# Tensor-engine warm-up matmuls at kernel start: the PSUM bank, width and count they use

A Trainium2 kernel in raw Bass, reviewed for correctness before it was run.

## The reference

~~~python
import numpy as np
import jax
import jax.numpy as jnp
def _softmax(x, axis=-1):
    return jax.nn.softmax(x, axis=axis)
def _gelu(x):
    return jax.nn.gelu(x, approximate=True)
def _silu(x):
    return jax.nn.silu(x)
def _sigmoid(x):
    return jax.nn.sigmoid(x)
def _layernorm(x, axis=-1, eps=1e-05):
    m = jnp.mean(x, axis=axis, keepdims=True)
    v = jnp.var(x, axis=axis, keepdims=True)
    return (x - m) / jnp.sqrt(v + eps)
def _scatter_add(tgt, idx, src, axis=0):
    return tgt.at[idx].add(src)
def _segment_sum(src, seg, n):
    return jax.ops.segment_sum(src, seg, n)
kernel_name = 'mk_vit_tower_postln_d1_tok_img1024_r4_00a3bc'
def setup_inputs(seed: int=0):
    np.random.seed(seed)
    _w = jnp.asarray
    def _rec_inputs():
        import jax
        import jax.numpy as jnp
        _rk = jax.random.key(seed)
        x = -0.00016672 + 0.999947 * jax.random.normal(jax.random.fold_in(_rk, 1), (64, 3, 96, 96), jnp.float32)
        return x
    x = _rec_inputs()
    def _L0_tok_setup():
        import jax, jax.numpy as jnp
        import numpy as np
        IMG = 96
        PATCH = 16
        C_IN = 3
        EMBED = 256
        NPH = IMG // PATCH
        NUM_PATCHES = NPH * NPH
        PATCH_DIM = PATCH * PATCH * C_IN
        key = jax.random.key(seed)
        k_x, k_w, k_b, k_cls, k_pos = jax.random.split(key, 5)
        x = jax.random.normal(k_x, (64, C_IN, IMG, IMG), dtype=jnp.float32)
        W = jax.random.normal(k_w, (EMBED, PATCH_DIM), dtype=jnp.float32) * (1.0 / np.sqrt(PATCH_DIM))
        b = jax.random.normal(k_b, (EMBED,), dtype=jnp.float32) * 0.01
        cls_token = jax.random.normal(k_cls, (1, 1, EMBED), dtype=jnp.float32) * 0.02
        pos_embed = jax.random.normal(k_pos, (1, NUM_PATCHES + 1, EMBED), dtype=jnp.float32) * 0.02
        return {'x': x, 'W': W, 'b': b, 'cls_token': cls_token, 'pos_embed': pos_embed}
    _L0_tok_all = _L0_tok_setup()
    _L0_tok_in = {k: v for k, v in _L0_tok_all.items() if k in ('W', 'b', 'cls_token', 'pos_embed')}
    del _L0_tok_all
    def _L0_attn_setup():
        import jax, jax.numpy as jnp
        import numpy as np
        HEADS = 16
        DIM_HEAD = 64
        T_MAX = DIM_HEAD
        def _cope(q, sim, pos_emb):
            G = jax.nn.sigmoid(sim)
            P = jnp.flip(jnp.cumsum(jnp.flip(G, axis=-1), axis=-1), axis=-1)
            P = jnp.minimum(P, T_MAX - 1)
            P_floor = jnp.floor(P)
            P_ceil_i = jnp.ceil(P).astype(jnp.int32)
            P_floor_i = P_floor.astype(jnp.int32)
            E = jnp.einsum('bnc,ct->bnt', q, pos_emb)
            E_ceil = jnp.take_along_axis(E, P_ceil_i, axis=-1)
            E_floor = jnp.take_along_axis(E, P_floor_i, axis=-1)
            w = P - P_floor
            return w * E_ceil + (1.0 - w) * E_floor
        key = jax.random.key(seed)
        ks = jax.random.split(key, 6)
        B, N, D = (1, 512, 256)
        inner = HEADS * DIM_HEAD
        return {'x': jax.random.normal(ks[0], (B, N, D), dtype=jnp.float32), 'Wq': jax.random.normal(ks[1], (D, inner), dtype=jnp.float32) * 0.02, 'Wkv': jax.random.normal(ks[2], (D, 2 * inner), dtype=jnp.float32) * 0.02, 'Wout': jax.random.normal(ks[3], (inner, D), dtype=jnp.float32) * 0.02, 'b_out': jnp.zeros((D,), dtype=jnp.float32), 'pos_emb': jax.random.normal(ks[4], (DIM_HEAD, T_MAX), dtype=jnp.float32) * 0.02}
    _L0_attn_all = _L0_attn_setup()
    _L0_attn_in = {k: v for k, v in _L0_attn_all.items() if k in ('Wq', 'Wkv', 'Wout', 'b_out', 'pos_emb')}
    del _L0_attn_all
    def _L0_ffn_setup():
        import jax, jax.numpy as jnp
        import numpy as np
        TOP_K = 2
        key = jax.random.key(seed)
        ks = jax.random.split(key, 8)
        B, S, H, F, E = (1, 256, 256, 256, 8)
        Fs = 2 * F
        s = lambda k, shape, scale: jax.random.normal(k, shape, dtype=jnp.float32) * scale
        return {'x': s(ks[0], (B, S, H), 1.0), 'router_w': s(ks[1], (H, E), 0.02), 'gate_w': s(ks[2], (E, H, F), 0.02), 'up_w': s(ks[3], (E, H, F), 0.02), 'down_w': s(ks[4], (E, F, H), 0.02), 'shared_gate_w': s(ks[5], (H, Fs), 0.02), 'shared_up_w': s(ks[6], (H, Fs), 0.02), 'shared_down_w': s(ks[7], (Fs, H), 0.02)}
    _L0_ffn_all = _L0_ffn_setup()
    _L0_ffn_in = {k: v for k, v in _L0_ffn_all.items() if k in ('router_w', 'gate_w', 'up_w', 'down_w', 'shared_gate_w', 'shared_up_w', 'shared_down_w')}
    del _L0_ffn_all
    return {'x': x, 'L0_tok_W': _L0_tok_in['W'], 'L0_tok_b': _L0_tok_in['b'], 'L0_tok_cls_token': _L0_tok_in['cls_token'], 'L0_tok_pos_embed': _L0_tok_in['pos_embed'], 'L0_attn_Wq': _L0_attn_in['Wq'], 'L0_attn_Wkv': _L0_attn_in['Wkv'], 'L0_attn_Wout': _L0_attn_in['Wout'], 'L0_attn_b_out': _L0_attn_in['b_out'], 'L0_attn_pos_emb': _L0_attn_in['pos_emb'], 'L0_ffn_router_w': _L0_ffn_in['router_w'], 'L0_ffn_gate_w': _L0_ffn_in['gate_w'], 'L0_ffn_up_w': _L0_ffn_in['up_w'], 'L0_ffn_down_w': _L0_ffn_in['down_w'], 'L0_ffn_shared_gate_w': _L0_ffn_in['shared_gate_w'], 'L0_ffn_shared_up_w': _L0_ffn_in['shared_up_w'], 'L0_ffn_shared_down_w': _L0_ffn_in['shared_down_w']}
def reference(x, L0_tok_W, L0_tok_b, L0_tok_cls_token, L0_tok_pos_embed, L0_attn_Wq, L0_attn_Wkv, L0_attn_Wout, L0_attn_b_out, L0_attn_pos_emb, L0_ffn_router_w, L0_ffn_gate_w, L0_ffn_up_w, L0_ffn_down_w, L0_ffn_shared_gate_w, L0_ffn_shared_up_w, L0_ffn_shared_down_w):
    import jax
    import jax.numpy as jnp
    def _L0_tok_ref(x, W, b, cls_token, pos_embed):
        import jax, jax.numpy as jnp
        import numpy as np
        IMG = 96
        PATCH = 16
        C_IN = 3
        EMBED = 256
        NPH = IMG // PATCH
        NUM_PATCHES = NPH * NPH
        PATCH_DIM = PATCH * PATCH * C_IN
        B, C, H, Wd = x.shape
        nph, npw = (H // PATCH, Wd // PATCH)
        patches = x.reshape(B, C, nph, PATCH, npw, PATCH)
        patches = patches.transpose(0, 2, 4, 1, 3, 5)
        patches = patches.reshape(B, nph * npw, C * PATCH * PATCH)
        proj = jnp.einsum('bnd,ed->bne', patches, W) + b
        cls = jnp.broadcast_to(cls_token, (B, 1, cls_token.shape[-1]))
        out = jnp.concatenate([cls, proj], axis=1) + pos_embed
        return out
    def _L0_attn_ref(x, Wq, Wkv, Wout, b_out, pos_emb):
        import jax, jax.numpy as jnp
        import numpy as np
        HEADS = 16
        DIM_HEAD = 64
        T_MAX = DIM_HEAD
        def _cope(q, sim, pos_emb):
            G = jax.nn.sigmoid(sim)
            P = jnp.flip(jnp.cumsum(jnp.flip(G, axis=-1), axis=-1), axis=-1)
            P = jnp.minimum(P, T_MAX - 1)
            P_floor = jnp.floor(P)
            P_ceil_i = jnp.ceil(P).astype(jnp.int32)
            P_floor_i = P_floor.astype(jnp.int32)
            E = jnp.einsum('bnc,ct->bnt', q, pos_emb)
            E_ceil = jnp.take_along_axis(E, P_ceil_i, axis=-1)
            E_floor = jnp.take_along_axis(E, P_floor_i, axis=-1)
            w = P - P_floor
            return w * E_ceil + (1.0 - w) * E_floor
        B, N, D = x.shape
        h, d = (HEADS, DIM_HEAD)
        scale = d ** (-0.5)
        q = x @ Wq
        kv = x @ Wkv
        k, v = jnp.split(kv, 2, axis=-1)
        def to_heads(t):
            return t.reshape(B, N, h, d).transpose(0, 2, 1, 3).reshape(B * h, N, d)
        q, k, v = (to_heads(q), to_heads(k), to_heads(v))
        sim = jnp.einsum('bid,bjd->bij', q, k) * scale
        sim = sim + _cope(q, sim, pos_emb)
        attn = jax.nn.softmax(sim, axis=-1)
        out = jnp.einsum('bij,bjd->bid', attn, v)
        out = out.reshape(B, h, N, d).transpose(0, 2, 1, 3).reshape(B, N, h * d)
        return out @ Wout + b_out
    def _L0_ffn_ref(x, router_w, gate_w, up_w, down_w, shared_gate_w, shared_up_w, shared_down_w):
        import jax, jax.numpy as jnp
        import numpy as np
        TOP_K = 2
        B, S, H = x.shape
        N = B * S
        xf = x.reshape(N, H)
        scores = jax.nn.softmax(xf @ router_w, axis=-1)
        topk_scores, topk_idx = jax.lax.top_k(scores, TOP_K)
        E = scores.shape[-1]
        combine = jnp.zeros((N, E), dtype=x.dtype).at[jnp.arange(N)[:, None], topk_idx].add(topk_scores)
        g = jnp.einsum('nh,ehf->enf', xf, gate_w)
        u = jnp.einsum('nh,ehf->enf', xf, up_w)
        y = jnp.einsum('enf,efh->enh', jax.nn.silu(g) * u, down_w)
        routed = jnp.einsum('enh,ne->nh', y, combine)
        shared = jax.nn.silu(xf @ shared_gate_w) * (xf @ shared_up_w) @ shared_down_w
        return (shared + routed).reshape(B, S, H)
    h = _L0_tok_ref(x, L0_tok_W, L0_tok_b, L0_tok_cls_token, L0_tok_pos_embed)
    h = _layernorm(h + _L0_attn_ref(h, L0_attn_Wq, L0_attn_Wkv, L0_attn_Wout, L0_attn_b_out, L0_attn_pos_emb), axis=-1)
    h = _layernorm(h + _L0_ffn_ref(h, L0_ffn_router_w, L0_ffn_gate_w, L0_ffn_up_w, L0_ffn_down_w, L0_ffn_shared_gate_w, L0_ffn_shared_up_w, L0_ffn_shared_down_w), axis=-1)
    return h
_drawn_inputs = setup_inputs
def setup_inputs(seed=0):
    import zlib
    import numpy as np
    out = dict(_drawn_inputs(seed))
    spreads = {'L0_attn_b_out': (0.0, 0.1)}
    factors = {'L0_tok_b': 5.267,
     'L0_attn_Wq': 8.0,
     'L0_attn_pos_emb': 8.0,
     'L0_ffn_router_w': 8.0,
     'L0_ffn_gate_w': 8.0,
     'L0_ffn_up_w': 8.0,
     'L0_ffn_down_w': 8.0,
     'L0_ffn_shared_gate_w': 8.0,
     'L0_ffn_shared_up_w': 8.0,
     'L0_ffn_shared_down_w': 8.0}
    for name, (base, spread) in spreads.items():
        noise = np.random.default_rng([zlib.crc32(name.encode()), seed]).standard_normal(out[name].shape)
        drawn = base * np.exp(spread * noise) if base else spread * noise
        out[name] = jnp.asarray(drawn.astype(out[name].dtype))
    for name, factor in factors.items():
        out[name] = (out[name] * factor).astype(out[name].dtype)
    return out
~~~

## The kernel before

This version read memory that it had not written, or went out of bounds:

~~~text
RuntimeError: Attempt to read data for psum tensor ps_S (id: 1) accessed memory that's partially uninitialized
~~~

Parts that the change does not touch are left out, as marked.

~~~python
from contextlib import ExitStack
import concourse.bass as bass
from concourse import mybir
ALU = mybir.AluOpType
ACT = mybir.ActivationFunctionType
F32 = mybir.dt.float32
I16 = mybir.dt.int16
I32 = mybir.dt.int32
U32 = mybir.dt.uint32
AX_X = mybir.AxisListType.X
def vit_tower(nc, x, tok_w, tok_b, cls_token, pos_embed, wq, wkv, wout, b_out, cope_emb,
              router_w, gate_w, up_w, down_w, sh_gate_w, sh_up_w, sh_down_w, out):
    P = 128
    IMGS, CH, SIDE, _ = x.shape
    EMB, PD = tok_w.shape
    TOK = pos_embed.shape[1]
    PATCH = 16
    NPH = SIDE // PATCH
    KE = EMB // P
    KP = PD // P
    INNER = wq.shape[1]
    DH = cope_emb.shape[0]
    HEADS = INNER // DH
    FT = INNER // P
    NEXP, _, FF = gate_w.shape
    SH = sh_gate_w.shape[1] // FF
    FC = SH * KE
    TOPK = 2
    TPG = 3
    ROWS = TPG * TOK
    G = -(-IMGS // TPG)
    G2 = G // 2
    LAST = IMGS - (G - 1) * TPG
    XR = 2 * TPG * CH * NPH
    NPAT = 2 * TPG * NPH * NPH
    COLS = 2 * ROWS
    FEW = (TPG + LAST) * TOK
    SL = TOK + 2
    KW = ROWS + SL
    BH = 3
    SLOTS_H = 6 * BH
    SCALE = float(DH) ** -0.5
    RNE = 12582912.0
    RNE_EVEN = 25165824.0
    EPS = 1e-5
    SHIFTS = [32, 16, 8, 4, 2]
    REAL = IMGS * TOK
    CAP = -(-REAL // P) * P
    NT = (TOPK * REAL - NEXP) // P + NEXP
    SLOTS = NEXP * CAP + NT * P
    AT_ONCE = 7
    NTX = NT + AT_ONCE - 4
    assert NT % 4 == 0 and NEXP == 8 and SLOTS % P == 0 and G % 2 == 0 and G2 > 4
    assert TOK + 1 < 64 and FF == 256 and EMB == 256 and ROWS <= P and XR <= P
    PER = 2
    CHUNK = PER * P
    chunks = [(row, P, PER) for row in range(0, REAL - CHUNK + 1, CHUNK)]
    chunks.append((REAL - REAL % CHUNK, REAL % CHUNK, 1))
    NCH = len(chunks)
    NROW = PER * (NCH - 1) + 1
    FULL = NCH - 3
    FIRST = PER * FULL
    TAIL = chunks[-1][1]
    assert TAIL == 64 and FIRST == 14
    with ExitStack() as ctx:
        def sb(name, shape, dt=F32):
            return ctx.enter_context(nc.sbuf_tensor(name, shape, dt))
        def sem(name):
            return ctx.enter_context(nc.semaphore(name))
# ... lines 70 to 86 left out
        earlier_than = sb("earlier_than", [P, P])
        ones = sb("ones", [P, P])
        x_flat = down_sb[:].rearrange("p x k e -> p (x k e)")
        x_sb = x_flat[:XR, :PATCH * SIDE]
# ... lines 91 to 101 left out
        simS = sb("simS", [P, 2, SLOTS_H, TOK])
        gate = sb("gate", [P, HEADS, SL])
        u = sb("u", [P, HEADS, SL])
        dE = sb("dE", [P, HEADS, SL], I16)
# ... lines 106 to 128 left out
        rec_places = (places(wkv_sb, "p k n -> p (k n)", PER * EMB) + places(wq_sb, "p k n -> p (k n)", PER * EMB))
        h1T_places = (places(tokT, "p c e -> p (c e)", KE * CHUNK) + rec_places[NCH:]
                      + places(patT, "p c n -> p (c n)", KE * CHUNK) + places(kT, "p f a r -> p (f a r)", KE * CHUNK)
                      + places(qT, "p f r -> p (f r)", KE * CHUNK))
        y_places = (places(gu_sb, "p x k j f -> p (x k j f)", TOPK * PER * EMB)
                    + places(down_sb, "p x k e -> p (x k e)", TOPK * PER * EMB))
# ... lines 135 to 138 left out
        def h1T(c, wide=False):
            _, parts, per = chunks[c]
            width = P if wide else per * parts
            return h1T_places[c][:, :KE * CHUNK].rearrange("p (k w) -> p k w", k=KE)[:, :, :width]
        def y_of(c):
            _, parts, per = chunks[c]
            return y_places[c][:parts, :TOPK * per * EMB].rearrange("p (j n e) -> p j n e", j=TOPK, n=per)
        hidS = v_sb[:].rearrange("p b (f w) -> p b f w", f=FC)
        thS = ex[:].rearrange("p h a -> p (h a)")[:, :2 * CHUNK].rearrange("p (i w) -> p i w", i=2)
        sgS = nb[:].rearrange("p h a -> p (h a)")[:, :2 * CHUNK].rearrange("p (i w) -> p i w", i=2)
        def inside(t, flat_as, *shapes):
            flat, at, views = t[:].rearrange(flat_as), 0, []
# ... lines 151 to 191 left out
        YB = 4
        y_sb = spare[:, 4 * P:4 * P + YB * EMB].rearrange("p (i e) -> p i e", i=YB)
        xg = attn[:].rearrange("p h b j -> p (h b j)")[:, :4 * EMB].rearrange("p (b e) -> p b e", b=4)
        thg = gate[:].rearrange("p h a -> p (h a)")[:, :2 * FF].rearrange("p (i f) -> p i f", i=2)
        sg = u[:].rearrange("p h a -> p (h a)")[:, :2 * FF].rearrange("p (i f) -> p i f", i=2)
        hid = q[:].rearrange("p h a -> p (h a)")[:, :2 * FF].rearrange("p (i f) -> p i f", i=2)
# ... lines 198 to 205 left out
        h_d = nc.dram_tensor("h_d", [G2, P, KE * COLS], F32, kind="Internal").ap()
        h1_d = nc.dram_tensor("h1_d", [REAL, EMB], F32, kind="Internal").ap()
        ids_d = nc.dram_tensor("ids_d", [SLOTS, 1], U32, kind="Internal").ap()
        y_d = nc.dram_tensor("y_d", [TOPK * REAL, EMB], F32, kind="Internal").ap()
        S = ctx.enter_context(nc.psum_tensor("ps_S", [P, 6, 512], F32))
        E = S[:, 4:6]
        X = ctx.enter_context(nc.psum_tensor("ps_X", [P, 2, 512], F32))
# ... lines 213 to 317 left out
        DVE_ATTN = 14
        DVE_SOFT = 3
        DVE_NORM = 4
        N_CONSTS = 21
# ... lines 322 to 343 left out
        IN_TURN = (0, 2, 1, 3)
# ... lines 345 to 353 left out
        BEFORE = 6
        N_TABLES = 7
# ... lines 356 to 359 left out
        LATER = range(so_far, NROW)
        ROUTED = X[:, 1]
# ... lines 362 to 464 left out
        N_W_FFN = 16 * (2 + 2 * KE)
        N_W_EXP = 16 * 3 * KE
        @block.gpsimd
        def _(pool):
            nc.gpsimd.memset(gate[:], 0.0).then_inc(zeroed, 1)
            nc.gpsimd.memset(scan_keep[:], 1.0).then_inc(consts, 1)
            nc.gpsimd.memset(ident[:], 1.0).then_inc(consts, 1)
            nc.gpsimd.memset(own_f[:], 1.0).then_inc(consts, 1)
            nc.gpsimd.memset(neg_half[:], -0.5).then_inc(consts, 1)
            nc.gpsimd.memset(ones[:], 1.0).then_inc(consts, 1)
            nc.gpsimd.memset(earlier_than[:], 1.0).then_inc(consts, 1)
            nc.gpsimd.memset(no_ids[:], TOPK * REAL).then_inc(consts, 1)
            for keep in keeps:
                nc.gpsimd.memset(keep[:], 1.0).then_inc(consts, 1)
            for table, pattern, start, row in (
                    (low_first[:], [[-1, NEXP]], NEXP, 0), (slot0[:], [[CAP, NEXP]], 0, 0),
                    (tile_no[:], [[1, NTX]], 0, 0), (tile_p[:], [[0, 1]], 0, 1),
                    (ids_f[:, :, :NROW - 1], [[REAL, TOPK], [CHUNK, NCH - 1], [1, PER]], 0, PER),
                    (ids_f[:, :, NROW - 1:], [[REAL, TOPK], [0, 1]], chunks[-1][0], 1)):
                nc.gpsimd.iota(table, pattern=pattern, base=start, channel_multiplier=row,
# ... lines 485 to 568 left out
            for c, (_, parts, per) in enumerate(chunks):
# ... lines 570 to 576 left out
                nc.gpsimd.tensor_tensor(shift2[:parts, c, :per], neg_mean[:parts, c, :per], rsc2[:parts, c, :per],
                                        ALU.mult).then_inc(shift_ready, 1)
        @block.tensor
        def _(pe):
            patch_banks = [S[:, 1], S[:, 2], S[:, 0]]
            q_banks = [S[:, 3], S[:, 0], S[:, 4], S[:, 5]]
            k_banks = [X[:, 0], S[:, 4], S[:, 5], S[:, 4]]
            def patches(p):
                pe.wait_ge(xp_ready, p + 1)
                apart(pe)
                for j, bank in enumerate(patch_banks):
                    for i in range(4):
                        half, c = divmod(4 * j + i, NPH)
                        mm = nc.tensor.transpose(bank[:, i * XR:(i + 1) * XR], xp_sb[:, c, P * half:P * half + P],
                                                 ident[:XR, :XR])
                    mm.then_inc(xt_done, 1)
            def embed(p):
                pe.wait_ge(xt_sb, p * 3 + 3)
                pt = patT[:, :, :].rearrange("p (h c) (b k r) -> p h c b k r", h=2, b=2 * TPG, k=CH)
                for m in range(KE):
                    for k in range(KP):
                        mm = nc.tensor.matmul(embedded(p, m), tokT[:, k, m * P:(m + 1) * P],
                                              pt[:, k % 2, :, :, k // 2, :], start=(k == 0), stop=(k == KP - 1))
                    mm.then_inc(emb_done, 1)
            def by_pair(bank, w, s, n):
                for i in range(2):
                    c = (2 * s + i) * P
                    for k in range(KE):
                        mm = nc.tensor.matmul(bank[:, i * COLS:i * COLS + n * TOK], w[:, k, c:c + P],
                                              hT[:, k, :n], start=(k == 0), stop=(k == KE - 1))
                return mm
            def queries(p, ahead):
                pe.wait_ge(hT_ready, p * KE + KE)
                if first(p):
                    pe.wait_ge(w_q, 16)
                for s in range(4):
                    if next_first(p):
                        if s == 2:
                            pe.wait_ge(k_sb, p * 4 + 4)
                        by_pair(q_banks[s], wq_sb, s, images(p)).then_inc(q_done, 1)
                        continue
                    if s == 1 and ahead:
                        pe.wait_ge(xt_sb, p * 3 + 6)
                    if s >= 2 and not first(p):
                        pe.wait_ge(ot_sb, p * 4 + s - 5)
                    by_pair(q_banks[s], wq_sb, s, images(p)).then_inc(q_done, 1)
            def keys(p):
                pe.wait_ge(hT_ready, p * KE + KE)
                if first(p):
                    pe.wait_ge(w_k, 16)
                for s in range(4):
                    if s == 1 and not first(p):
                        pe.wait_ge(sim_sb, p * 4)
                        pe.wait_ge(table_sb, p * 2)
                    if s == 3:
                        pe.wait_ge(k_sb, p * 4 + 2)
                    by_pair(k_banks[s], wkv_sb, s, images(p)).then_inc(k_done, 1)
            def score(p, a):
                r = rows_of(p * 2 + a)
                if a == 0:
                    pe.wait_ge(k_sb, p * 4 + 4)
                for f in range(FT):
                    if a == 0 and f % 3 == 0:
                        pe.wait_ge(q_sb, p * 4 + 2 + f // 3)
                    if a == 1 and first(p):
                        if f == 0:
                            pe.wait_ge(sim_sb, 2)
                            pe.wait_ge(table_sb, 1)
                    elif a == 1 and f in (3, 6):
                        pe.wait_ge(ot_sb, p * 4 + f // 3 - 2)
                    for odd in range(2):
                        part = slice(odd * DH, odd * DH + DH)
                        bank, col = score_at(f, odd)
                        mm = nc.tensor.matmul(S[:r, bank, col:col + KW], qT[part, f, a * ROWS:a * ROWS + r],
                                              kT[part, f, a], start=True, stop=True)
                mm.then_inc(sim_done, 1)
            def values(p, a, s):
                r = rows_of(p * 2 + a)
                if first(p) and a == 0 and s == 0:
                    pe.wait_ge(w_v, 16)
                if a == 1:
                    pe.wait_ge(v_ready, p * 4 + 1 + s)
                elif s == 1 and not first(p):
                    pe.wait_ge(h1_ready, p * 2)
                for k in range(KE):
                    mm = nc.tensor.matmul(X[:r, 1 - s], hT[:, k].rearrange("p b t -> p (b t)")[:, a * ROWS:a * ROWS + r],
                                          wkv_sb[:, k, INNER + 512 * s:INNER + 512 * s + 512],
                                          start=(k == 0), stop=(k == KE - 1))
                mm.then_inc(v_done, 1)
            def turn_weights(g, ahead):
                r = rows_of(g)
                if ahead:
                    pe.wait_ge(sim_sb, g * 2 + 4)
                    pe.wait_ge(table_sb, g + 2)
                for j, s in enumerate(IN_TURN):
                    pe.wait_ge(attn_ready, g * 4 + j + 1)
                    bank, at = turned_at(g, j)
                    for i in range(4):
                        own = attn[:r, 4 * s + i] if r == ROWS else attn[:r, 4 * s + i, 0]
                        mm = nc.tensor.transpose(S[:r, bank, at + i * r:at + i * r + r], own, ident[:r, :r])
                    mm.then_inc(at_done, 1)
            def outputs(g, a):
                r = rows_of(g)
                for half in range(2):
                    pe.wait_ge(at_sb, g * 4 + 2 * half + 2)
                    for f in range(4 * half, 4 * half + 4):
                        for odd in range(2):
                            h = 2 * f + odd
                            mm = nc.tensor.matmul(S[odd * DH:odd * DH + DH, 4 + half, f % 4 * ROWS:f % 4 * ROWS + r],
                                                  v_sb[:r, a, h * DH:h * DH + DH], attnT[:r, odd * FT + f, :r],
                                                  start=True, stop=True)
                    mm.then_inc(o_done, 1)
            def residual(p, bank):
                pe.wait_ge(ot_sb, p * 4 + 4)
                w = images(p) * TOK
                for m in range(KE):
                    for f in range(FT):
                        mm = nc.tensor.matmul(bank[:, m * COLS:m * COLS + w], wout_sb[:, f, m * P:(m + 1) * P],
                                              oT[:, f, :w], start=(f == 0), stop=(f == FT - 1))
                mm.then_inc(res_done, 1)
            def by_tokens(p, bank):
                pe.wait_ge(res_ready, p * KE + KE)
                for a in range(2):
                    r = rows_of(p * 2 + a)
                    for m in range(KE):
                        mm = nc.tensor.transpose(bank[:r, a * EMB + m * P:a * EMB + (m + 1) * P],
                                                 resT[:, m, a * ROWS:a * ROWS + r], ident[:])
                mm.then_inc(tok_done, 1)
            def turn(c):
                _, parts, per = chunks[c]
                pe.wait_ge(rec_in[c], 16)
                if c == 0:
                    pe.wait_ge(v_ready, 2 * G)
                elif c == 1:
                    pe.wait_ge(sim_sb, 2 * G)
                    pe.wait_ge(table_sb, G)
                elif c < FULL:
                    pe.wait_ge(h1t_sb, c - 1)
                elif c == FULL:
                    pe.wait_ge(h1_ready, 2 * G2)
                elif c == FULL + 1:
                    pe.wait_ge(rlg_ready, 1)
                else:
                    pe.wait_ge(h1t_sb, c - 1)
                bank = turned_in(c)
                for k in range(KE):
                    for n in range(per):
                        at = k * CHUNK + n * P
                        mm = nc.tensor.transpose(bank[:, at:at + parts], rec(c)[:, n, k * P:(k + 1) * P],
                                                 ident[:parts, :parts])
                mm.then_inc(h1t_done, 1)
            def route(c):
                pe.wait_ge(h1t_sb, c + 1)
                if c == 0:
                    pe.wait_ge(w_ffn, N_W_FFN)
                if c == FULL:
                    pe.wait_ge(ot_sb, 2 * G)
                if c == NCH - 1:
                    pe.wait_ge(tail_zeroed, 1)
                for n in range(chunks[c][2]):
                    at = (PER * c + n) * NEXP
                    for k in range(KE):
                        mm = nc.tensor.matmul(logits_in(c)[:, at:at + NEXP], h1T(c, True)[:, k] if c == NCH - 1
                                              else h1T(c)[:, k, n * P:(n + 1) * P], rw_sb[:, k, :],
                                              start=(k == 0), stop=(k == KE - 1))
                mm.then_inc(rout_done, 1)
            def shared_part(c, f, j):
                w = chunks[c][1] * chunks[c][2]
                for k in range(KE):
                    lo = f % KE * P
                    mm = nc.tensor.matmul(S[:, f % 2, j * CHUNK:j * CHUNK + w],
                                          sgu_sb[:, f // KE, k, j, lo:lo + P], h1T(c)[:, k],
                                          start=(k == 0), stop=(k == KE - 1))
                if j == 1:
                    mm.then_inc(sh_gu, 1)
            def shared_hidden(c, f0=0, f1=FC):
                pe.wait_ge(h1t_sb, c + 1)
                for f in range(f0, f1):
                    pe.wait_ge(sh_hid, c * FC + f - 1)
                    for j in range(2):
                        shared_part(c, f, j)
            def pair(p, ahead, ahead2):
                if not next_first(p):
                    queries(p, ahead)
                score(p, 0)
                for s in range(2):
                    values(p, 0, s)
                values(p, 1, 0)
                if not first(p):
                    turn_weights(p * 2 - 1, True)
                values(p, 1, 1)
                if not first(p):
                    outputs(p * 2 - 1, 1)
                score(p, 1)
                if ahead:
                    pe.wait_ge(v_ready, p * 4 + 4)
                    embed(p + 1)
                if not first(p):
                    pe.wait_ge(v_ready, p * 4 + 3)
                    residual(p - 1, X[:, 1])
                if ahead:
                    keys(p + 1)
                else:
                    for c in range(FULL):
                        turn(c)
                if first(p):
                    queries(1, True)
                    pe.wait_ge(q_sb, 4 + 2)
                turn_weights(p * 2, True)
                if not first(p):
                    if ahead:
                        pe.wait_ge(k_sb, p * 4 + 5)
                    else:
                        pe.wait_ge(h1t_sb, FULL)
                    by_tokens(p - 1, X[:, 0])
                if first(p):
                    pe.wait_ge(q_sb, 4 + 4)
                elif ahead:
                    pe.wait_ge(k_sb, p * 4 + 8)
                else:
                    pe.wait_ge(h1t_sb, FULL - 1)
                outputs(p * 2, 0)
                if ahead2:
                    patches(p + 2)
                if not ahead:
                    pe.wait_ge(at_sb, 4 * (G - 1))
                    for c in range(FULL):
                        route(c)
                        if c % 2 == 0:
                            shared_part(0, c // 4, c // 2 % 2)
            def warm(n):
                for _ in range(n):
                    nc.tensor.matmul(S[:, 3, :CHUNK], ones[:, :], gate[:, :7].rearrange("p h t -> p (h t)")[:, :CHUNK],
                                     start=True, stop=True)
            def turn_tok(s):
                pe.wait_ge(w_tok[s], 16)
                for j in range(2):
                    for m in range(KE):
                        mm = nc.tensor.transpose(S[:, 3 + s, j * EMB + m * P:j * EMB + m * P + P],
                                                 w_nat[:, m, (2 * s + j) * P:(2 * s + j + 1) * P], ident[:])
                mm.then_inc(setup_t, 1)
            def embed_part(s):
                pe.wait_ge(setup_sb, s + 1)
                pt = patT[:, :, :].rearrange("p (h c) (b k r) -> p h c b k r", h=2, b=2 * TPG, k=CH)
                for m in range(KE):
                    for k in (2 * s, 2 * s + 1):
                        mm = nc.tensor.matmul(X[:, m, :NPAT], tokT[:, k, m * P:(m + 1) * P],
                                              pt[:, k % 2, :, :, k // 2, :], start=(k == 0), stop=(k == KP - 1))
                    if s == 2:
                        mm.then_inc(emb_done, 1)
            pe.wait_ge(consts, 5)
            pe.wait_ge(zeroed, 1)
            warm(6)
            pe.wait_ge(consts, N_CONSTS)
            pe.wait_ge(w_small, 64)
            n = TOK + 3
            for m in range(KE):
                mm = nc.tensor.transpose(X[:, 1, m * n:(m + 1) * n], pe_nat[:, m * P:(m + 1) * P], ident[:n, :n])
            mm.then_inc(setup_t, 1)
            warm(1)
            pe.wait_ge(xp_other, 1)
            patches(0)
            turn_tok(0)
            turn_tok(1)
            pe.wait_ge(pos_sb, 1)
            pe.wait_ge(xt_sb, 3)
            embed_part(0)
            turn_tok(2)
            embed_part(1)
            embed_part(2)
            pe.wait_ge(tables, N_TABLES)
            pe.wait_ge(zeroed, 1)
            keys(0)
            patches(1)
            pe.wait_ge(w_o, 16)
            pair(0, True, True)
            pair(1, True, True)
            with pe.Fori(2, G2 - 2) as p:
                pair(p, True, True)
            pair(G2 - 2, True, False)
            pair(G2 - 1, False, False)
            def rank(b, t0, t1):
                pe.wait_ge(chosen_ready, b + 1)
                picks = chosen[:, t0:t1].rearrange("p t e -> p (t e)")
                n = (t1 - t0) * NEXP
                nc.tensor.matmul(E[:, 1, :n], earlier_than[:, :], picks, start=True, stop=True)
                nc.tensor.matmul(E[:, 1, 256:256 + n], ones[:, :], picks, start=True, stop=True
                                 ).then_inc(rank_done, 1)
            def shared_out(c):
                _, parts, per = chunks[c]
                pe.wait_ge(sh_hid, c * FC + FC)
                if c == 0:
                    pe.wait_ge(h1_ready, 2 * G2 + 2)
                else:
                    pe.wait_ge(sh_rec, c)
                for n in range(per):
                    for f in range(FC):
                        mm = nc.tensor.matmul(S[:parts, 2 + n, :EMB], hidS[:, c % 2, f, n * P:n * P + parts],
                                              sdown_sb[:, f], start=(f == 0), stop=(f == FC - 1))
                mm.then_inc(sh_down, 1)
            turn_weights(G - 1, False)
            outputs(G - 1, 1)
            residual(G2 - 1, S[:, 2])
            by_tokens(G2 - 1, S[:, 3])
            rank(0, 0, FIRST)
            shared_hidden(0, 2, FC)
            shared_hidden(1)
            turn(FULL)
            route(FULL)
            shared_out(0)
            for c in range(FULL + 1, NCH):
                turn(c)
                route(c)
            shared_hidden(2)
            shared_out(1)
            rank(1, FIRST, NROW)
            for c in range(3, BEFORE - 1):
                shared_hidden(c)
                shared_out(c - 1)
            shared_hidden(BEFORE - 1)
            pe.wait_ge(lists_num, 1)
            nc.tensor.transpose(E[:, 1, :NT], lists_f[:NT, :], ident[:NT, :NT]).then_inc(lists_t, 1)
            shared_out(BEFORE - 2)
            shared_out(BEFORE - 1)
            def transpose_x(t, turn, b):
                pe.wait_ge(tile_x[b], turn * 16 + 16)
                for k in range(KE):
                    mm = nc.tensor.transpose(X[:, b % 2, k * P:(k + 1) * P], xg[:, b, k * P:(k + 1) * P], ident[:])
                mm.then_inc(tile_xt, 1)
            def experts(four):
                named = nc.tensor.value_load(tile_experts[0:1, bass.ds(four, 1)], min_val=0,
                                             max_val=NEXP ** AT_ONCE - 1)
                of = []
                for n in range(4):
                    of.append(nc.tensor.snap(named >> (3 * n) & (NEXP - 1)))
                return of
            def gate_up_tile(t, i):
                pe.wait_ge(tile_xt_sb, t + 1)
                pe.wait_ge(tile_held, t + 1)
                for j in range(2):
                    for f in range(KE):
                        for k in range(KE):
                            mm = nc.tensor.matmul(S[:, i, j * FF + f * P:j * FF + f * P + P],
                                                  held[:, i, k, j, f * P:f * P + P], xgT[:, i, k],
                                                  start=(k == 0), stop=(k == KE - 1))
                mm.then_inc(tile_gu, 1)
            def tile(turn, b, ahead, e):
                t, i = turn * 4 + b, b % 2
                if ahead >= 3:
                    transpose_x(t + 3, turn + (b + 3) // 4, (b + 3) % 4)
                pe.wait_ge(tile_hid, t + 1)
                if ahead >= 2:
                    gate_up_tile(t + 2, i)
                for k in range(KE):
                    mm = nc.tensor.matmul(E[:, i, :EMB], hid[:, i, k * P:(k + 1) * P],
                                          down_sb[:, bass.ds(e, 1), k].rearrange("p o f -> p (o f)"),
                                          start=(k == 0), stop=(k == KE - 1))
                mm.then_inc(tile_y, 1)
            pe.wait_ge(w_exp, N_W_EXP)
            pe.wait_ge(tiles_named, 1)
            pe.wait_ge(ids_ready, 2)
            pe.wait_ge(sh_hid, BEFORE * FC)
            pe.wait_ge(sh_rec, BEFORE)
            transpose_x(0, 0, 0)
            transpose_x(1, 0, 1)
            gate_up_tile(0, 0)
            transpose_x(2, 0, 2)
            gate_up_tile(1, 1)
            with pe.Fori(0, NT // 4 - 1) as four:
                of = experts(four)
                for b in range(4):
                    tile(four, b, 3, of[b])
            of = experts(NT // 4 - 1)
            for b in range(4):
                tile(NT // 4 - 1, b, min(3, 3 - b), of[b])
            pe.wait_ge(tile_hid, NT)
            for c in range(BEFORE, NCH):
                shared_hidden(c)
                if c > BEFORE:
                    shared_out(c - 1)
            shared_out(NCH - 1)
        @block.scalar
        def _(act):
            patch_banks = [S[:, 1], S[:, 2], S[:, 0]]
            q_banks = [S[:, 3], S[:, 0], S[:, 4], S[:, 5]]
            k_banks = [X[:, 0], S[:, 4], S[:, 5], S[:, 4]]
            def patches(p):
                for j, bank in enumerate(patch_banks):
                    act.wait_ge(xt_done, p * 3 + j + 1)
                    nc.scalar.copy(patT[:, 4 * j:4 * j + 4], bank[:, :4 * XR].rearrange("p (c n) -> p c n", n=XR)
                                   ).then_inc(xt_sb, 1)
            def queries(p, s):
                act.wait_ge(q_done, p * 4 + s + 1)
                w = images(p) * TOK
                nc.scalar.copy(qT[:, 2 * s:2 * s + 2, :w],
                               q_banks[s][:, :2 * COLS].rearrange("p (f r) -> p f r", f=2)[:, :, :w]).then_inc(q_sb, 1)
            def keys(p, s):
                act.wait_ge(k_done, p * 4 + s + 1)
                nc.scalar.copy(kT[:, 2 * s:2 * s + 2, :, :ROWS],
                               k_banks[s][:, :2 * COLS].rearrange("p (f a r) -> p f a r", f=2, a=2)).then_inc(k_sb, 1)
            def own(g, a, b, p0, p1, signal):
                nc.scalar.copy(own_place(a, p0, p1), own_scores(b, p0, p1)).then_inc(signal, 1)
            def score(p, a, step):
                g = p * 2 + a
                if step == 0:
                    act.wait_ge(sim_done, g + 1)
                    if a == 0 and not first(p):
                        act.wait_ge(table_sb, g + 1)
                    if not first(p):
                        act.wait_ge(logits, g - 1)
                    if rows_of(g) < ROWS:
                        nc.scalar.copy(own_place(a, 0, TOK), own_scores(0, 0, TOK)).then_inc(sim_sb, 2)
                        return
                    own(g, a, 1, 32, 64, sim_part)
                    own(g, a, 2, 64, ROWS, sim_part)
                    own(g, a, 0, 0, 32, sim_part)
                elif rows_of(g) == ROWS:
                    act.wait_ge(sim_part, g * 3 + 2)
                    own(g, a, 0, 32, TOK, sim_sb)
                    own(g, a, 1, 64, 2 * TOK, sim_sb)
            def tables_out(p, a):
                g = p * 2 + a
                r = rows_of(g)
                if not first(p):
                    act.wait_ge(table_read, g - 1)
                nc.scalar.copy(table[:r, a].rearrange("p (k h) t -> p k h t", h=BH),
                               S[:r, :, :BH * KW].rearrange("p k (h c) -> p k h c", h=BH)[:, :, :, ROWS:]
                               ).then_inc(table_sb, 1)
            def gates(p, a):
                g = p * 2 + a
                act.wait_ge(sim_sb, g * 2 + 2)
                r = rows_of(g)
                nc.scalar.activation(by_side(th, r), by_side(simS[:, a], r), ACT.Tanh, scale=0.5 * SCALE).then_inc(tanh_sb, 1)
                act.wait_ge(tanh_sb, g + 1)
                nc.scalar.activation(gate[:r, :, 1:1 + TOK], th[:r], ACT.Copy, bias=0.5, scale=-0.5
                                     ).then_inc(gate_ready, 1)
            def distance(g):
                act.wait_ge(q_ready, g + 1)
                r = rows_of(g)
                nc.scalar.activation(qpos[:r], q[:r, :, 1:1 + TOK], ACT.Relu, scale=2.0 ** 30).then_inc(q_split, 1)
                nc.scalar.activation(qabs[:r], q[:r, :, 1:1 + TOK], ACT.Abs).then_inc(q_split, 1)
            def values(p, a, s):
                act.wait_ge(v_done, p * 4 + 2 * a + s + 1)
                r = rows_of(p * 2 + a)
                nc.scalar.copy(v_sb[:r, a, 512 * s:512 * s + 512], X[:r, 1 - s]
                               ).then_inc(v_ready, 1)
            def weights(g, j0=0, j1=4):
                r = rows_of(g)
                for j in range(j0, j1):
                    s = IN_TURN[j]
                    bank, at = turned_at(g, j)
                    act.wait_ge(at_done, g * 4 + (j + 1 if r == ROWS else j // 2 * 2 + 2))
                    nc.scalar.copy(attnT[:r, 4 * s:4 * s + 4, :r],
# ... lines 1030 to 1217 left out
        def _(dve):
# ... lines 1219 to 1229 left out
            A = Steps(dve_attn, DVE_ATTN)
            N = Steps(dve_soft, DVE_SOFT)
            M = Steps(dve_norm, DVE_NORM)
            V = nc.vector
# ... lines 1234 to 1248 left out
            def cope(g, a, part):
                r = rows_of(g)
                near, looked = by_side(table[:, a], r), by_side(nb, r)
                if part == 1:
                    dve.wait_ge(gate_ready, g + 1)
                    A.did(V.tensor_tensor_scan(flat(u, r)[:, ::-1], flat(scan_keep, r)[:, ::-1],
                                               flat(gate, r)[:, ::-1], 0.0, ALU.mult, ALU.add))
                if part == 2:
                    A.settle(g)
# ... lines 1258 to 1405 left out
            R = Steps(dve_rout, 0)
            def choose(b, c0, c1, t0, t1):
                T = t1 - t0
# ... lines 1409 to 1445 left out
            def slots(b, t0, t1):
                T = t1 - t0
# ... lines 1448 to 1477 left out
            H = Steps(dve_shared, 0)
            def shared(c, f):
# ... lines 1480 to 1485 left out
                H.settle(0)
                V.scalar_tensor_tensor(hidS[:, c % 2, f, :w], sgS[:, i, :w], 0.5, S[:, i, CHUNK:CHUNK + w],
                                       ALU.mult, ALU.mult).then_inc(sh_hid, 1)
            def shared_sum(c):
# ... lines 1490 to 1492 left out
            W = Steps(dve_tab, 0)
# ... lines 1494 to 1588 left out
            L = Steps(dve_last, 0)
# ... lines 1590 to 1614 left out
_INS = ['x', 'L0_tok_W', 'L0_tok_b', 'L0_tok_cls_token', 'L0_tok_pos_embed', 'L0_attn_Wq', 'L0_attn_Wkv',
        'L0_attn_Wout', 'L0_attn_b_out', 'L0_attn_pos_emb', 'L0_ffn_router_w', 'L0_ffn_gate_w', 'L0_ffn_up_w',
        'L0_ffn_down_w', 'L0_ffn_shared_gate_w', 'L0_ffn_shared_up_w', 'L0_ffn_shared_down_w']
_OUTS = [((64, 37, 256), 'float32')]
def kernel(**inputs):
# ... lines 1620 to 1625 left out
    for name in _INS:
        a = _np.ascontiguousarray(inputs[name])
        arrays[f"in_{name}_dram"] = a
        args.append(nc.dram_tensor(f"in_{name}_dram", a.shape, _mybir.dt.from_np(a.dtype), kind="ExternalInput").ap())
    for i, (shape, dtype) in enumerate(_OUTS):
        dt = _mybir.dt.from_np(_np.dtype(dtype))
        args.append(nc.dram_tensor(f"out_{i}_dram", shape, dt, kind="ExternalOutput").ap())
# ... lines 1633 to 1637 left out
~~~

## The change

Before real work arrives, the tensor engine runs dummy matmuls of `ones` against the zeroed `gate` tile so that its clock is up when the first transposes start. The new version runs three 512-column matmuls in place of six 256-column ones. It aims them at `S[:, 2]`, so the whole of that bank also holds zeros before the attention loop reads score banks as one rectangular block. The single later warm-up matmul uses the same form.

~~~diff
--- before.py
+++ after.py
@@ -805,9 +805,9 @@
                         if c % 2 == 0:
                             shared_part(0, c // 4, c // 2 % 2)
             def warm(n):
                 for _ in range(n):
-                    nc.tensor.matmul(S[:, 3, :CHUNK], ones[:, :], gate[:, :7].rearrange("p h t -> p (h t)")[:, :CHUNK],
+                    nc.tensor.matmul(S[:, 2], ones[:, :], gate[:].rearrange("p h t -> p (h t)")[:, :512],
                                      start=True, stop=True)
             def turn_tok(s):
                 pe.wait_ge(w_tok[s], 16)
                 for j in range(2):
@@ -825,9 +825,9 @@
                     if s == 2:
                         mm.then_inc(emb_done, 1)
             pe.wait_ge(consts, 5)
             pe.wait_ge(zeroed, 1)
-            warm(6)
+            warm(3)
             pe.wait_ge(consts, N_CONSTS)
             pe.wait_ge(w_small, 64)
             n = TOK + 3
             for m in range(KE):
~~~

## The check

The check is the build for the chip, then a run in the instruction-level simulator with its race detector on. The run must end, and the outputs must be finite and agree with the reference within bounds. The ways it can end:

A. it passes
B. a data race: two accesses to the same memory (SBUF, PSUM or DRAM) that nothing orders, a PSUM bank conflict among them
C. a semaphore race: a wait that different increments can meet, or an increment or clear that is not ordered with a wait and can change what the wait sees
D. deadlock or hang: instructions wait on each other for ever, whether the build finds the cycle, the simulator stops, or the run times out
E. NaN or inf turns up in an output or on the way
F. wrong values: finite, but they differ from the reference by more than the check allows
G. a read of memory that was never written or still holds another tile's data, or an access out of bounds
H. the build refuses the kernel: no space, an operand or instruction that the hardware rules do not allow, or a check of the builder such as low-precision accumulation
I. the chip stops the program with an error

## The review, before the run

**What failed before.** `tables_out` reads `S[:r, :, :BH * KW]` as six banks of three slots, then keeps columns `ROWS:` of each slot.
- TOK = 37, ROWS = 111, SL = 39, KW = 150, so there are 18 slots for 16 heads.
- The waits in `score` (`f % 3 == 0` for a = 0, `f in (3, 6)` for a = 1) fit even heads in banks 0–2 and odd heads in banks 3–5, three per bank. `score_at` itself is not shown.
- The third slots of banks 2 and 5 are then never written by `score`, yet columns 411–449 of both are read.

**Who wrote those columns.**
- Bank 5: `turn_tok(2)` writes `S[:, 3 + s, j * EMB + m * P ...]`, which is 4 × 128 = 512 columns on 128 partitions. It is fully written.
- Bank 2: before the first score, only `patches` writes it, four blocks of XR = 108, so columns 0–431. Columns 432–449 were unwritten, which matches the reported error on `ps_S`.

**After the change.** `warm` writes `S[:, 2]`, all 512 columns and 128 partitions, with `start=True`. Columns 432–511 become zero, and nothing needs to write them again before the first table read. The spare slot's copy in `table` is finite and belongs to no head.

**Loss of the old target.** Bank 3 no longer gets warm-up zeros, but `turn_tok(0)` fills all 512 columns of it before any read.

**Other block reads of S at the start.**
- `own_scores` should need only the first 111 columns of a slot. In bank 2's spare slot that is at most column 410, inside what `patches` wrote.
- The `queries` and `keys` copies read 2 × COLS = 444 columns, and `by_pair` writes 444 for a full pair. The short last pair finds earlier data.

**Shapes.** `gate` flattens to 16 × 39 = 624, so `[:, :512]` is in range. The output is 512 fp32, exactly one bank. K = M = 128. `values` already uses 512-column fp32 matmuls.

**Ordering of the operands.**
- `ones` is the fifth `consts` increment in the pool's order (scan_keep, ident, own_f, neg_half, ones), so `pe.wait_ge(consts, 5)` covers it. The visible increments all come from the pool.
- The memset of the full `gate` increments `zeroed`, which PE waits for. The read now spans heads 0–13 rather than 0–6, but the memset covers all 16.
- The next visible writer of `gate` is `gates` on the scalar engine. It follows `sim_sb`, which follows `sim_done`, a PE increment far behind both warm-ups. PE matmuls complete in program order, so that reuse is ordered.

**Bank 2 conflicts.** No visible code on another engine touches S before `xt_done`, and `patches(0)` follows `warm(1)` on the same engine. While `warm(1)` runs, the position table may be read from `X[:, 1]`, a different bank. The Trainium skill's PSUM page makes collisions a matter of bank and quadrant, so these are apart.

**Written bits.** Each warm matmul opens and closes its own group in bank 2, and no accumulation is open there. The embedding groups split across `embed_part` live in X banks 0 and 1. `turn_tok(2)` between them clears only bank 5.

**Semaphores.** `warm` increments nothing, so going from six calls to three changes no count and cannot create a deadlock.

**Numerics.** The result is 1 × 0 summed, exactly zero, and no head uses it.

**Least trusted place.** The previous run stopped at the first table read, so it says nothing about the routing, shared-expert and expert phases. The visible PE waits of the first pairs hold: S0 after `xt_sb` 6, banks 4 and 5 after `q_sb` 3 and 4, and `keys(1)` after `sim_sb` 4 and `table_sb` 2. The later vector and scalar code is largely unseen. A hidden alias of `gate` heads 7–13 written during setup would also race with the wider read, but the full memset makes that unlikely.

Chances: A 0.79, B 0.06, C 0.02, D 0.02, E 0.01, F 0.04, G 0.04, H 0.01, I 0.01.

Forecast: A

## The result

The version failed with a data race.

~~~text
PsumBankConflict: PSUM bank conflict (core 0): PE WRITE(ps_S) and the earlier Activation READ(ps_S) both use PSUM bank 1, partitions 0-31, and nothing orders them: the earlier instruction is Activation instruction #63 and engine PE is only synchronized with Activation instructions through #58. Two engines may not access one 2048-byte PSUM bank within the same 32-partition quadrant at the same time, reads included and whether or not their bytes overlap (here partitions 0-127 on Activation and 0-110 on PE): the bank is one single-ported RAM per partition and the hardware does not arbitrate. On trn2 the NEFF runs to completion and NRT reports TRAINIUM_NC_ERROR_TYPE_PSUM_COLLISION (NRT_EXEC_COMPLETED_WITH_ERR, code 1004), a colliding read can return corrupted data and a colliding Activation or DVE write is mostly dropped; measured for every pairing of a PE write, an Activation read or write and a DVE read or write in one block, clean across quadrants and across banks. Order the two with a semaphore wait, or put them on different banks. (neuron-cc's scheduler fences such pairs, in a pass concourse does not run; Tile serializes the accesses to each PSUM bank.)
Prior Instruction I-2987 : ACT TensorCopy wait:S[xt_done]>=7 out=[dt.float32@patT_set:[[1296, 128], [1, 432]]] in=[dt.float32@ps_S_set+512:[[3072, 128], [1, 432]]]  update:S[xt_sb]++1
Current Instruction I-1191 :  PE Matmult wait:S[q_sb]>=7 out=[dt.float32@ps_S_set+512:[[3072, 111], [1, 150]]] in=[dt.float32@kT_set+900:[[2400, 64], [1, 150]], dt.float32@qT_set+666:[[1776, 64], [1, 111]]] start_tensor_calc=True stop_tensor_calc=True tile_size=(64, 128) tile_position=(0, 0) 
~~~

## The repair

A later version passed the same check. Against the failing version:

~~~diff
--- before.py
+++ after.py
@@ -750,19 +750,21 @@
                 if j == 1:
                     mm.then_inc(sh_gu, 1)
             def shared_hidden(c, f0=0, f1=FC):
                 pe.wait_ge(h1t_sb, c + 1)
                 for f in range(f0, f1):
                     pe.wait_ge(sh_hid, c * FC + f - 1)
                     for j in range(2):
                         shared_part(c, f, j)
             def pair(p, ahead, ahead2):
-                if not next_first(p):
+                if next_first(p):
+                    pe.wait_ge(xt_sb, p * 3 + 6)
+                else:
                     queries(p, ahead)
                 score(p, 0)
                 for s in range(2):
                     values(p, 0, s)
                 values(p, 1, 0)
                 if not first(p):
                     turn_weights(p * 2 - 1, True)
                 values(p, 1, 1)
                 if not first(p):
~~~

## Why

**Decoding the message.** The Activation instruction waits for `xt_done` >= 7, reads 432 columns at `ps_S` + 512 (bank 1) and writes `patT`. In the scalar engine's `patches(p)` the wait is `act.wait_ge(xt_done, p * 3 + j + 1)`, so 7 means p = 2, j = 0.

The PE instruction waits for `q_sb` >= 7. In `score` that wait is `pe.wait_ge(q_sb, p * 4 + 2 + f // 3)`, so p = 1 and f // 3 = 1. The operands agree: `kT` + 900 is 3 × 300 and `qT` + 666 is 3 × 222, so f = 3, a = 0, odd = 0. This is `score(1, 0)` writing bank 1 while the scalar engine may still be copying the transposed patches of pair 2 out of it.

**PE order.**
1. In `pair(0)`, `if first(p):` calls `queries(1, True)` early. PE then waits for `q_sb` 8 and runs `outputs(0, 0)`.
2. `if ahead2: patches(p + 2)` issues the transposes of `patches(2)` into S[:, 1], S[:, 2] and S[:, 0].
3. `pair(1)` skips `queries`, because of `if not next_first(p):`, and goes straight to `score(1, 0)`.

**Why nothing orders the two.** The guard on these banks is in `queries`: `if s == 1 and ahead: pe.wait_ge(xt_sb, p * 3 + 6)`. For p = 1 it would ask for 9, the third copy of `patches(2)`. The `next_first` branch above it ends in `continue`, so p = 1 never reaches it. Nor could it wait there: that call stands before `patches(2)` on PE, which would then wait for copies of transposes it had not issued.

The waits inside `score(1, 0)` add nothing. `k_sb` 8 was already met in `queries(1)`, and `q_sb` 6, 7 and 8 are covered by `pe.wait_ge(q_sb, 4 + 4)`. This fits the message: PE is synchronised through Activation #58, and the copy is #63. The next printed PE wait for `xt_sb` 9 is in `embed(2)`, after both scores of `pair(1)`.

**The change under review did not cause this.** It touches only `warm`. The queries, score and patches code is the same before and after, and the earlier version stopped on an uninitialised read. The new run got past the first two table copies, because `turn_weights(0, True)` waits for `table_sb` 2 before `pair(1)`.

**The repair.** The new branch `pe.wait_ge(xt_sb, p * 3 + 6)` under `if next_first(p):` waits for 9 at the head of `pair(1)`. That is after `patches(2)` was issued and before the first score write. It covers all three copies and so banks 0, 1 and 2, and it is the wait the steady pairs already get from `queries`. It is a real ordering, not a way of quieting the checker. The `else:` with `queries(p, ahead)` keeps the old path. Nothing else differs from the failing version, and the repaired one passed.

**Not settled.** `score_at` and `next_first` are not shown; that `next_first` holds for p = 1 is read from the early `queries(1, True)` call. By the three-slot layout, f = 0 to 2 would write bank 0, whose copy is the last of the three, so that bank was exposed too. Why bank 1 is reported first depends on simulator order that is not shown. Which instruction is Activation #58 is also unknown.

## On a chip

The fault could do harm on a chip: the Trainium skill's PSUM page measures a PE write against a ScalarE read in one bank and quadrant as a collision, with status 1004 and mostly wrong data in the colliding read. By the code, a score written before the copy would also replace transposed patches, so `patT` would hold wrong values. Whether the two meet in time on a chip is not run.

## The review in hindsight

The step that went wrong is "The visible PE waits of the first pairs hold: S0 after `xt_sb` 6". The value 6 is p × 3 + 6 for p = 0, the guard after `patches(1)`. It was taken to stand for the first pairs together, and the review does not mention the value for p = 1, which is 9.

The printed code shows that it is missing. `queries` takes the `next_first` branch and hits `continue` before the `s == 1 and ahead` wait. `pair` calls `queries(1, True)` before `patches(2)`, and `pair(1)` starts with `score`. Listing the PE steps from `patches(2)` to `score(1, 0)` and checking each wait against values already reached would have left no wait on `xt_sb`.

The section on bank conflicts covered only the warm-up matmuls. The least trusted place was put in the later phases and the unseen code, while the fault lay in visible PE code one pair beyond the earlier stop.

The reading of the change itself stands: the new run passed the first table copies, and the race is not in the changed lines.

## What to carry to other kernels

When a change clears an early stop, review the code that will now run for the first time, starting just beyond the stop. Where a peeled first trip moves a step earlier or skips it, list the waits that step carried and find where each one now happens for that trip. On a semaphore that is not cleared or lowered in between, a wait whose value the engine has already seen orders nothing new, so compare every wait's number with those already met. In PSUM do this for each bank and quadrant across engines, reads included.
